# A change to a kernel

A Trainium2 kernel in raw Bass. Each change is traced through the code before it is run; then its result is given, and at the end why.

## The inputs

From the reference program:

~~~python
kernel_name = 'mk_dlrm_tower_d1_rec_r8_49f18b'
~~~

The reference program's inputs, by name, type and shape:

~~~text
r_dense_features: float32 [2048, 128]
ids: int32 [2048, 26]
tbl_0: float32 [125000, 128]
tbl_1: float32 [12500, 128]
tbl_2: float32 [1250, 128]
tbl_3: float32 [1250, 128]
tbl_4: float32 [1250, 128]
tbl_5: float32 [1000, 128]
tbl_6: float32 [1000, 128]
tbl_7: float32 [12500, 128]
tbl_8: float32 [12500, 128]
tbl_9: float32 [1250, 128]
tbl_10: float32 [12500, 128]
tbl_11: float32 [1250, 128]
tbl_12: float32 [1000, 128]
tbl_13: float32 [12500, 128]
tbl_14: float32 [1000, 128]
tbl_15: float32 [12500, 128]
tbl_16: float32 [12500, 128]
tbl_17: float32 [1250, 128]
tbl_18: float32 [12500, 128]
tbl_19: float32 [1250, 128]
tbl_20: float32 [1000, 128]
tbl_21: float32 [1000, 128]
tbl_22: float32 [1250, 128]
tbl_23: float32 [1000, 128]
tbl_24: float32 [1250, 128]
tbl_25: float32 [1250, 128]
W_top1: float32 [607, 512]
b_top1: float32 [512]
W_top2: float32 [512, 256]
b_top2: float32 [256]
W_top3: float32 [256, 1]
~~~

## The kernel

This version passes the check below.

~~~python
import concourse.bass as bass
from concourse import mybir
from contextlib import ExitStack
P = 128
def rectangles(n):
    room = -(-n * (n - 1) // 2 // P) * P
    for rows in range(n, 0, -1):
        found, j1, at = [], n, 0
        while j1 > 1:
            for r in range(min(rows, j1 - 1), 0, -1):
                rest = (j1 - r) * (j1 - r - 1) // 2
                left, step = j1 - r - 1, max(r - 1, 1)
                least = (left // step) * step * (step - 1) // 2
                if at + r * (j1 - 1) + rest + least <= room:
                    break
            found.append((j1 - r, j1, at))
            at += r * (j1 - 1)
            j1 -= r
        if at <= room:
            return found, room
    raise ValueError(n)
def chunk_rows(n_rows):
    return max(r for r in range(1, P + 1) if n_rows % r == 0)
def dlrm_tower(nc, cold_ids, hot_ids, dense, cold, hot, w_dense, w_pairs, b1, w2, b2, w3, out):
    fp32, fp32r, int32 = mybir.dt.float32, mybir.dt.float32r, mybir.dt.int32
    ACT, ALU = mybir.ActivationFunctionType, mybir.AluOpType
    B, D = dense.shape
    HOT = len(hot)
    N = 1 + len(cold) + HOT
    NC = 1 + len(cold)
    H1, H2 = w2.shape[1] * P, w2.shape[2]
    M1, M2 = H1 // P, H2 // P
    TILES = B // P
    SIDES = 2
    STEPS = TILES // SIDES
    SB = SIDES * P
    RECTANGLES, PLACES = rectangles(N)
    C = PLACES // P
    Q = 4
    GROUPS = [range(q, min(q + Q, NC)) for q in range(0, NC, Q)]
    S = 32
    R = chunk_rows(hot[0].shape[0])
    CH = [t.shape[0] // R for t in hot]
    assert all(t.shape[0] % R == 0 for t in hot)
    AHEAD = 2
    NSTAGE = 2
    OH = 3
    PER_VISIT = 512 // SB
    LOTS = [range(h, min(h + PER_VISIT, HOT)) for h in range(0, HOT, PER_VISIT)]
    NT = 3
    VISITS = [("T", side, q) for side in range(SIDES) for q in range(len(GROUPS))] \
        + [("hot", 0, m) for m in range(len(LOTS))]
    per_step = [len(range(k, len(VISITS), NT)) for k in range(NT)]
    before_loop = [0] * NT
    for n in range(len(VISITS) - len(LOTS), len(VISITS)):
        before_loop[n % NT] += 1
    def visit(i, what, side, q):
        n = VISITS.index((what, side, q))
        return n % NT, i * per_step[n % NT] + (before_loop[n % NT] + n // NT)
    def filled(i, side, q):
        n = VISITS.index(("T", side, q))
        return n % NT, i * len(range(n % NT, SIDES * len(GROUPS), NT)) + (n // NT + 1)
    def on_scalar(side, q):
        return side == 1 or q % 2 == 0
    BOTH, FIRST, SECOND = slice(0, SB), slice(0, P), slice(P, SB)
    ctx = ExitStack()
    with ctx:
        def sb(name, shape, dt=fp32):
            return ctx.enter_context(nc.sbuf_tensor(name, shape, dt))
        def pb(name):
            return ctx.enter_context(nc.psum_tensor(name, [P, 512], fp32))
        def sem(name):
            return ctx.enter_context(nc.semaphore(name))
        idx = [sb(f"idx{s}", [P, NC - 1], int32) for s in range(SIDES)]
        rows = [sb(f"rows{s}", [P, NC, D]) for s in range(SIDES)]
        featT = [sb(f"featT{s}", [P, P * N + S]) for s in range(SIDES)]
        square = sb("square", [P, N - 1, S])
        pairs = sb("pairs", [P, PLACES])
        pairsT = [sb(f"pairsT_{x}", [P, C, SB], fp32r) for x in ("high", "low")]
        denseT = [sb(f"denseT_{x}", [P, SB], fp32r) for x in ("high", "low")]
        hid1 = sb("hid1", [P, M1, SB])
        hid1_parts = [sb(f"hid1_{x}", [P, M1, SB], fp32r) for x in ("high", "low")]
        hid2 = sb("hid2", [P, M2, SB])
        ident = sb("ident", [P, P])
        row_no_int = sb("row_no_int", [P, max(CH)], int32)
        row_no = sb("row_no", [P, max(CH)])
        ids_wide = sb("ids_wide", [P, HOT, SB], int32)
        onehot = [sb(f"onehot{o}", [P, max(CH), SB], fp32r) for o in range(OH)]
        table = [[sb(f"table{h}_{x}", [P, CH[h], D], fp32r) for x in ("high", "low")] for h in range(HOT)]
        wd = [sb(f"wd_{x}", [P, H1], fp32r) for x in ("high", "low")]
        wp = [sb(f"wp_{x}", [P, C, H1], fp32r) for x in ("high", "low")]
        STAGE = max(2 * H1, max(CH) * D, M1 * H2, -(-B // NSTAGE))
        stages = sb("stages", [P, NSTAGE * STAGE])
        stage = [stages[:, s * STAGE:(s + 1) * STAGE] for s in range(NSTAGE)]
        y_row = stages[0:1, 0:B]
        wd_sum = hid2[:, :, :].rearrange("p m b -> p (m b)")[:, 0:H1]
        w2s = [sb(f"w2_{x}", [P, M1, H2], fp32r) for x in ("high", "low")]
        w3s = sb("w3s", [P, M2])
        b1s = sb("b1s", [P, M1])
        b2s = sb("b2s", [P, M2])
        bankT = [pb(f"bankT{k}") for k in range(NT)]
        gram = ctx.enter_context(nc.psum_tensor("gram", [P, S, S], fp32))
        bankZ = pb("bankZ")
        bankH = [pb(f"bankH{k}") for k in range(2)]
        idx_loaded = [sem(f"idx_loaded{s}") for s in range(SIDES)]
        gathers_begun = sem("gathers_begun")
        dense_loaded = [sem(f"dense_loaded{s}") for s in range(SIDES)]
        rows_loaded = [[sem(f"rows_loaded{s}_{q}") for q in range(len(GROUPS))] for s in range(SIDES)]
        rows_used = [sem(f"rows_used{s}") for s in range(SIDES)]
        bankT_full = [sem(f"bankT_full{k}") for k in range(NT)]
        bankT_free = [sem(f"bankT_free{k}") for k in range(NT)]
        ident_zero = sem("ident_zero")
        ident_ready = sem("ident_ready")
        row_no_counted = sem("row_no_counted")
        row_no_ready = sem("row_no_ready")
        slack_ready = sem("slack_ready")
        small_loaded = sem("small_loaded")
        staged = [sem(f"staged{s}") for s in range(NSTAGE)]
        wd_summed = sem("wd_summed")
        high_ready = sem("high_ready")
        split_ready = sem("split_ready")
        ids_wide_loaded = sem("ids_wide_loaded")
        onehot_ready = sem("onehot_ready")
        onehot_used = sem("onehot_used")
        gram_full = sem("gram_full")
        square_ready = sem("square_ready")
        pairs_ready = sem("pairs_ready")
        bankZ_full = sem("bankZ_full")
        pairsT_high_ready = sem("pairsT_high_ready")
        pairsT_ready = sem("pairsT_ready")
        dense_high_ready = sem("dense_high_ready")
        denseT_ready = sem("denseT_ready")
        bankH_full = [sem(f"bankH_full{k}") for k in range(2)]
        hid1_full = sem("hid1_full")
        hid1_high_ready = sem("hid1_high_ready")
        hid1_ready = sem("hid1_ready")
        hid2_ready = sem("hid2_ready")
        y_taken = sem("y_taken")
        y_stored = sem("y_stored")
        ids_t = cold_ids.rearrange("(t p) f -> t p f", p=P)
        dense_t = dense.rearrange("(t p) d -> t p d", p=P)
        def staged_view(n, parts, width):
            return stage[n % NSTAGE][0:parts, 0:width]
        SPLITS = []
        for h in range(HOT):
            SPLITS.append((hot[h].rearrange("(c p) d -> p c d", p=R),
                           staged_view(len(SPLITS), R, CH[h] * D).rearrange("p (c d) -> p c d", d=D),
                           [table[h][x][0:R, :, :] for x in range(2)]))
        TABLES_SPLIT = len(SPLITS)
        for c in range(0, C, 2):
            m = min(2, C - c)
            SPLITS.append((w_pairs[:, c:c + m, :],
                           staged_view(len(SPLITS), P, m * H1).rearrange("p (c h) -> p c h", h=H1),
                           [wp[x][:, c:c + m, :] for x in range(2)]))
        SPLITS.append((w2, staged_view(len(SPLITS), P, M1 * H2).rearrange("p (c h) -> p c h", h=H2),
                       [w2s[x][:, :, :] for x in range(2)]))
        DENSE_STAGE = len(SPLITS)
        dense_parts = stage[DENSE_STAGE % NSTAGE][:, 0:2 * H1].rearrange("p (a h) -> p a h", a=2)
        block = ctx.enter_context(nc.Block())
        def by_sample(side):
            return featT[side][:, 0:P * N].rearrange("p (b n) -> p b n", n=N)
        def wait(eng, semaphore, value):
            if not isinstance(value, int) or value > 0:
                eng.wait_ge(semaphore, value)
        @block.sync
        def _(sp):
            def load_tile(i, side):
                t = i * SIDES + side
                sp.dma_start(idx[side][:, :], ids_t[bass.ds(t, 1), :, :].rearrange("a p f -> p (a f)"))\
                  .then_inc(idx_loaded[side], 16)
                sp.dma_start(rows[side][:, 0, :], dense_t[bass.ds(t, 1), :, :].rearrange("a p d -> p (a d)"))\
                  .then_inc(dense_loaded[side], 16)
            def load_ids_wide(i):
                sp.dma_start(ids_wide[:, :, :], hot_ids[:, bass.ds(i * SB, SB)].partition_broadcast(P))\
                  .then_inc(ids_wide_loaded, 16)
            load_tile(0, 0)
            for n in range(DENSE_STAGE + 1):
                wait(sp, split_ready, n - NSTAGE + 1)
                view, src = (SPLITS[n][1], SPLITS[n][0]) if n < DENSE_STAGE else (dense_parts, w_dense)
                sp.dma_start(view, src).then_inc(staged[n % NSTAGE], 16)
                if n == 0:
                    load_ids_wide(0)
                if n == NSTAGE - 1:
                    load_tile(0, 1)
            with sp.Fori(0, STEPS - 1) as i:
                sp.wait_ge(onehot_ready, (i + 1) * HOT)
                load_ids_wide(i + 1)
                for side in range(SIDES):
                    sp.wait_ge(rows_used[side], i + 1)
                    load_tile(i + 1, side)
            sp.wait_ge(y_taken, STEPS + 2)
            sp.dma_start(out.rearrange("b a -> a b"), y_row[:, :]).then_inc(y_stored, 16)
            sp.wait_ge(y_stored, 16)
        @block.gpsimd
        def _(pool):
            nc.gpsimd.memset(ident[:, :], 0.0).then_inc(ident_zero, 1)
            nc.gpsimd.iota(row_no_int[:, :], [[R, max(CH)]], base=0, channel_multiplier=1).then_inc(row_no_counted, 1)
            pool.wait_ge(ident_zero, 1)
            nc.gpsimd.affine_select(out=ident[:, :], in_=ident[:, :], compare_op=ALU.not_equal, fill=1.0,
                                    base=0, pattern=[[-1, P]], channel_multiplier=1).then_inc(ident_ready, 1)
            with pool.Fori(0, STEPS) as i:
                for side in range(SIDES):
                    pool.wait_ge(idx_loaded[side], i * 16 + 16)
                    nc.gpsimd.sem_inc(gathers_begun, 1)
                    for q, group in enumerate(GROUPS):
                        for slot in group:
                            if slot:
                                f = slot - 1
                                nc.gpsimd.indirect_dma_start(
                                    rows[side][:, slot, :], None, cold[f][:, :],
                                    bass.IndirectOffsetOnAxis(ap=idx[side][:, f:f + 1], axis=0),
                                ).then_inc(rows_loaded[side][q], 16)
        @block.tensor
        def _(pe):
            def hot_rows(i, m):
                k, before = visit(i, "hot", 0, m)
                wait(pe, bankT_free[k], before)
                for h in LOTS[m]:
                    pe.wait_ge(onehot_ready, (i + 1) * HOT + (h + 1))
                    o = bankT[k][:, (h - LOTS[m][0]) * SB:(h - LOTS[m][0] + 1) * SB]
                    hot1 = onehot[h % OH]
                    for c in range(CH[h]):
                        for x in range(2):
                            last = nc.tensor.matmul(o, table[h][x][0:R, c, :], hot1[0:R, c, :],
                                                    start=c == x == 0, stop=c == CH[h] - 1 and x == 1)
                    last.then_inc(onehot_used, 1)
            def transpose_group(i, side, q):
                k, before = visit(i, "T", side, q)
                gathered = len([slot for slot in GROUPS[q] if slot])
                pe.wait_ge(rows_loaded[side][q], i * (16 * gathered) + 16 * gathered)
                if q == 0:
                    pe.wait_ge(dense_loaded[side], i * 16 + 16)
                wait(pe, bankT_free[k], before)
                for n, slot in enumerate(GROUPS[q]):
                    last = nc.tensor.transpose(bankT[k][:, n * P:(n + 1) * P], rows[side][:, slot, :], ident[:, :])
                last.then_inc(bankT_full[k], 1)
            def products(i, side):
                upto = VISITS.index(("T", side, len(GROUPS) - 1))
                for k in range(NT):
                    pe.wait_ge(bankT_free[k], i * per_step[k] + (before_loop[k] + len(range(k, upto + 1, NT))))
                x = featT[side]
                for g in range(S):
                    for a in range(P // S):
                        at = (a * S + g) * N
                        last = nc.tensor.matmul(gram[a * S:(a + 1) * S, g, 0:N - 1], x[:, at:at + S],
                                                x[:, at + 1:at + N], start=True, stop=True)
                        if g == a == 0:
                            last.then_inc(rows_used[side], 1)
                last.then_inc(gram_full, 1)
            def transpose_pairs(i, side):
                pe.wait_ge(pairs_ready, i * SIDES + (side + 1))
                if side:
                    pe.wait_ge(pairsT_ready, i * SIDES + side)
                for c in range(C):
                    last = nc.tensor.transpose(bankZ[:, c * P:(c + 1) * P], pairs[:, c * P:(c + 1) * P], ident[:, :])
                last.then_inc(bankZ_full, 1)
            def layer1(n, cols, half):
                if half:
                    pe.wait_ge(y_taken, n + 1)
                for m in (2 * half, 2 * half + 1):
                    w, wide = slice(m * P, (m + 1) * P), cols.stop - cols.start
                    o = bankH[half][:, (m % 2) * wide:(m % 2 + 1) * wide]
                    blocks = [([wd[x][:, w] for x in range(2)], [denseT[x][:, cols] for x in range(2)])]
                    blocks += [([wp[x][:, c, w] for x in range(2)], [pairsT[x][:, c, cols] for x in range(2)])
                               for c in range(C)]
                    for b, (weight, value) in enumerate(blocks):
                        nc.tensor.matmul(o, weight[0], value[0], start=b == 0, stop=False)
                        nc.tensor.matmul(o, weight[0], value[1], start=False, stop=False)
                        last = nc.tensor.matmul(o, weight[1], value[0], start=False, stop=b == C)
                last.then_inc(bankH_full[half], 1)
            def layer2(n, cols):
                pe.wait_ge(hid1_ready, n * 2 + 2)
                wide = cols.stop - cols.start
                for m in range(M2):
                    o, w = bankH[0][:, m * wide:(m + 1) * wide], slice(m * P, (m + 1) * P)
                    for c in range(M1):
                        value = [hid1_parts[x][:, c, cols] for x in range(2)]
                        nc.tensor.matmul(o, w2s[0][:, c, w], value[0], start=c == 0, stop=False)
                        nc.tensor.matmul(o, w2s[0][:, c, w], value[1], start=False, stop=False)
                        last = nc.tensor.matmul(o, w2s[1][:, c, w], value[0], start=False, stop=c == M1 - 1)
                last.then_inc(bankH_full[0], 1)
            def layer3(n, cols):
                pe.wait_ge(hid2_ready, n + 1)
                for c in range(M2):
                    last = nc.tensor.matmul(bankH[1][0:1, 0:cols.stop - cols.start], w3s[:, c:c + 1],
                                            hid2[:, c, cols], start=c == 0, stop=c == M2 - 1)
                last.then_inc(bankH_full[1], 1)
            def step(i, first=False, last=False):
                def second_tile(groups):
                    for q in groups:
                        transpose_group(i, 1, q)
                for q in range(len(GROUPS)):
                    transpose_group(i, 0, q)
                if not first:
                    pe.wait_ge(pairsT_ready, i * SIDES)
                    pe.wait_ge(denseT_ready, i * SIDES)
                    layer1(i - 1, BOTH, 0)
                    layer1(i - 1, BOTH, 1)
                products(i, 0)
                if not last:
                    second_tile(range(len(GROUPS)))
                    transpose_pairs(i, 0)
                if not first:
                    layer2(i - 1, BOTH)
                if last:
                    transpose_pairs(i, 0)
                    layer3(i - 1, BOTH)
                    second_tile(range(len(GROUPS)))
                    pe.wait_ge(pairsT_ready, i * SIDES + 1)
                    pe.wait_ge(denseT_ready, i * SIDES + 1)
                    layer1(i, FIRST, 0)
                    products(i, 1)
                    layer1(i, FIRST, 1)
                    transpose_pairs(i, 1)
                    layer2(i, FIRST)
                    layer3(i, FIRST)
                    return
                products(i, 1)
                if not first:
                    layer3(i - 1, BOTH)
                for m in range(len(LOTS)):
                    if m == 2:
                        transpose_pairs(i, 1)
                    hot_rows(i, m)
            for side in range(SIDES):
                pe.wait_ge(slack_ready, side + 1)
            for m in range(len(LOTS)):
                hot_rows(-1, m)
            pe.wait_ge(ident_ready, 1)
            step(0, first=True)
            pe.wait_ge(split_ready, len(SPLITS) + 1)
            pe.wait_ge(small_loaded, 3 * 16)
            with pe.Fori(1, STEPS - 1) as i:
                step(i)
            step(STEPS - 1, last=True)
            pe.wait_ge(pairsT_ready, STEPS * SIDES)
            pe.wait_ge(denseT_ready, STEPS * SIDES)
            layer1(STEPS, SECOND, 0)
            layer1(STEPS, SECOND, 1)
            layer2(STEPS, SECOND)
            layer3(STEPS, SECOND)
        def copy_group(i, eng, copy, side, q):
            k, count = filled(i, side, q)
            eng.wait_ge(bankT_full[k], count)
            group = GROUPS[q]
            src = bankT[k][:, 0:len(group) * P].rearrange("p (n b) -> p n b", b=P)
            dst = by_sample(side)[:, :, group[0]:group[-1] + 1].rearrange("p b n -> p n b")
            copy(dst, src).then_inc(bankT_free[k], 1)
        @block.scalar
        def _(act):
            nc.scalar.sem_inc(y_taken, 1)
            for dst, src in ((w3s[:, :], w3), (b1s[:, :], b1), (b2s[:, :], b2)):
                act.dma_start(dst, src).then_inc(small_loaded, 16)
            def high(n, source, part):
                act.wait_ge(staged[n % NSTAGE], (n // NSTAGE + 1) * 16)
                nc.scalar.copy(part, source).then_inc(high_ready, 1)
            def copy_hot(i, m):
                k, _ = visit(i, "hot", 0, m)
                act.wait_ge(onehot_used, (i + 1) * HOT + (LOTS[m][-1] + 1))
                lot, first = LOTS[m], NC + LOTS[m][0]
                src = bankT[k][:, 0:len(lot) * SB].rearrange("p (n s b) -> p n s b", s=SIDES, b=P)
                for side in range(SIDES):
                    last = nc.scalar.copy(by_sample(side)[:, :, first:first + len(lot)].rearrange("p b n -> p n b"),
                                          src[:, :, side, :])
                last.then_inc(bankT_free[k], 1)
            def pairs_high(i, side):
                act.wait_ge(bankZ_full, i * SIDES + (side + 1))
                nc.scalar.copy(pairsT[0][:, :, side * P:(side + 1) * P],
                               bankZ[:, 0:C * P].rearrange("p (c b) -> p c b", b=P)).then_inc(pairsT_high_ready, 1)
            def hidden1(n, cols):
                wide = cols.stop - cols.start
                for half in range(2):
                    act.wait_ge(bankH_full[half], n * 2 + 1)
                    for m in (2 * half, 2 * half + 1):
                        last = nc.scalar.activation(hid1[:, m, cols], bankH[half][:, (m % 2) * wide:(m % 2 + 1) * wide],
                                                    ACT.Relu, bias=b1s[:, m:m + 1])
                    last.then_inc(hid1_full, 1)
            def hidden2(n, cols):
                wide = cols.stop - cols.start
                act.wait_ge(bankH_full[0], n * 2 + 2)
                for m in range(M2):
                    last = nc.scalar.activation(hid2[:, m, cols], bankH[0][:, m * wide:(m + 1) * wide],
                                                ACT.Relu, bias=b2s[:, m:m + 1])
                last.then_inc(hid2_ready, 1)
            def result(n, start, wide):
                act.wait_ge(bankH_full[1], n * 2 + 2)
                nc.scalar.copy(y_row[:, bass.ds(start, wide)], bankH[1][0:1, 0:wide]).then_inc(y_taken, 1)
            def step(i, first=False, last=False):
                def copy_groups(side, groups):
                    for q in groups:
                        if on_scalar(side, q):
                            copy_group(i, act, nc.scalar.copy, side, q)
                copy_groups(0, range(len(GROUPS)))
                if not first:
                    hidden1(i - 1, BOTH)
                if not last:
                    copy_groups(1, range(len(GROUPS)))
                    pairs_high(i, 0)
                if not first:
                    hidden2(i - 1, BOTH)
                if last:
                    pairs_high(i, 0)
                    result(i - 1, (i - 1) * SB, SB)
                    copy_groups(1, range(len(GROUPS)))
                    hidden1(i, FIRST)
                    pairs_high(i, 1)
                    hidden2(i, FIRST)
                    result(i, i * SB, P)
                    return
                if not first:
                    result(i - 1, (i - 1) * SB, SB)
                for m in range(len(LOTS)):
                    if m == 2:
                        pairs_high(i, 1)
                    copy_hot(i, m)
            for h in range(HOT):
                high(h, SPLITS[h][1], SPLITS[h][2][0])
                if h >= AHEAD and (h - AHEAD) % PER_VISIT == PER_VISIT - 1:
                    copy_hot(-1, (h - AHEAD) // PER_VISIT)
                    copied = (h - AHEAD) // PER_VISIT + 1
            for n, (_, view, parts) in enumerate(SPLITS[TABLES_SPLIT:], TABLES_SPLIT):
                high(n, view, parts[0])
            for m in range(copied, len(LOTS)):
                copy_hot(-1, m)
            act.wait_ge(wd_summed, 1)
            nc.scalar.copy(wd[0][:, :], wd_sum[:, :]).then_inc(high_ready, 1)
            act.wait_ge(small_loaded, 3 * 16)
            step(0, first=True)
            with act.Fori(1, STEPS - 1) as i:
                step(i)
            step(STEPS - 1, last=True)
            hidden1(STEPS, SECOND)
            hidden2(STEPS, SECOND)
            result(STEPS, STEPS * SB - P, P)
        @block.vector
        def _(dve):
            def low(n, source, parts):
                dve.wait_ge(high_ready, n + 1)
                nc.vector.tensor_tensor(parts[1], source, parts[0].bitcast(fp32), ALU.subtract)\
                  .then_inc(split_ready, 1)
            def onehots(i, h):
                if h == 0:
                    dve.wait_ge(ids_wide_loaded, i * 16 + 32)
                wait(dve, onehot_used, (i + 1) * HOT + (h - OH + 1))
                for c in range(CH[h]):
                    last = nc.vector.tensor_scalar(onehot[h % OH][0:R, c, :], ids_wide[0:R, h, :],
                                                   row_no[0:R, c:c + 1], None, ALU.is_equal)
                last.then_inc(onehot_ready, 1)
            def dense_parts_of(i, side):
                k, before = visit(i, "T", side, 0)
                dve.wait_ge(bankT_free[k], before + 1)
                source, mine = by_sample(side)[:, :, 0], slice(side * P, (side + 1) * P)
                nc.vector.tensor_copy(denseT[0][:, mine], source).then_inc(dense_high_ready, 1)
                dve.wait_ge(dense_high_ready, i * SIDES + (side + 1))
                nc.vector.tensor_tensor(denseT[1][:, mine], source, denseT[0][:, mine].bitcast(fp32),
                                        ALU.subtract).then_inc(denseT_ready, 1)
            def triangle(i, side):
                dve.wait_ge(gram_full, i * SIDES + (side + 1))
                nc.vector.transpose(square[:, :, :], gram[:, :, 0:N - 1].rearrange("p g j -> p j g"))\
                  .then_inc(square_ready, 1)
                dve.wait_ge(square_ready, i * SIDES + (side + 1))
                for j0, j1, at in RECTANGLES:
                    width = j1 - 1
                    last = nc.vector.tensor_copy(
                        pairs[:, at:at + (j1 - j0) * width].rearrange("p (j i) -> p j i", i=width),
                        square[:, j0 - 1:j1 - 1, 0:width])
                last.then_inc(pairs_ready, 1)
            def pairs_low(i, side):
                dve.wait_ge(pairsT_high_ready, i * SIDES + (side + 1))
                mine = slice(side * P, (side + 1) * P)
                nc.vector.tensor_tensor(pairsT[1][:, :, mine], bankZ[:, 0:C * P].rearrange("p (c b) -> p c b", b=P),
                                        pairsT[0][:, :, mine].bitcast(fp32), ALU.subtract).then_inc(pairsT_ready, 1)
            def hidden1_parts(n, cols, half):
                dve.wait_ge(hid1_full, n * 2 + (half + 1))
                source = hid1[:, 2 * half:2 * half + 2, cols]
                parts = [hid1_parts[x][:, 2 * half:2 * half + 2, cols] for x in range(2)]
                nc.vector.tensor_copy(parts[0], source).then_inc(hid1_high_ready, 1)
                dve.wait_ge(hid1_high_ready, n * 2 + (half + 1))
                nc.vector.tensor_tensor(parts[1], source, parts[0].bitcast(fp32), ALU.subtract)\
                  .then_inc(hid1_ready, 1)
            def step(i, first=False, last=False):
                def make(*which):
                    if not last:
                        for h in which:
                            onehots(i, h)
                for side in range(SIDES):
                    for q in range(len(GROUPS)):
                        if not on_scalar(side, q):
                            copy_group(i, dve, nc.vector.tensor_copy, side, q)
                    if side == 0:
                        make(*range(OH))
                        if not first:
                            hidden1_parts(i - 1, BOTH, 0)
                            hidden1_parts(i - 1, BOTH, 1)
                        triangle(i, 0)
                        pairs_low(i, 0)
                        dense_parts_of(i, 0)
                dense_parts_of(i, 1)
                if last:
                    hidden1_parts(i, FIRST, 0)
                triangle(i, 1)
                if last:
                    hidden1_parts(i, FIRST, 1)
                make(*range(OH, HOT))
                pairs_low(i, 1)
            for side in range(SIDES):
                nc.vector.memset(featT[side][:, P * N:P * N + S], 0.0).then_inc(slack_ready, 1)
            dve.wait_ge(row_no_counted, 1)
            nc.vector.tensor_copy(row_no[:, :], row_no_int[:, :]).then_inc(row_no_ready, 1)
            dve.wait_ge(row_no_ready, 1)
            for h in range(HOT):
                _, view, parts = SPLITS[h]
                low(h, view, parts)
                dve.wait_ge(split_ready, h + 1)
                onehots(-1, h)
            for n, (_, view, parts) in enumerate(SPLITS[TABLES_SPLIT:], TABLES_SPLIT):
                low(n, view, parts)
            dve.wait_ge(staged[DENSE_STAGE % NSTAGE], (DENSE_STAGE // NSTAGE + 1) * 16)
            nc.vector.tensor_tensor(wd_sum[:, :], dense_parts[:, 0, :], dense_parts[:, 1, :], ALU.add)\
              .then_inc(wd_summed, 1)
            low(DENSE_STAGE, wd_sum[:, :], [wd[x][:, :] for x in range(2)])
            step(0, first=True)
            with dve.Fori(1, STEPS - 1) as i:
                step(i)
            step(STEPS - 1, last=True)
            for half in range(2):
                hidden1_parts(STEPS, SECOND, half)
N_TABLES = 26
N_HOT = 7
def kernel(**inputs):
    import numpy as _np
    import concourse.bacc as _bacc
    from concourse import mybir as _mybir
    from concourse.bass_utils import run_bass_kernel_spmd as _run
    dense, ids = _np.asarray(inputs["r_dense_features"]), _np.asarray(inputs["ids"])
    tables = [_np.asarray(inputs[f"tbl_{f}"]) for f in range(N_TABLES)]
    w1, w2, w3 = (_np.asarray(inputs[n]) for n in ("W_top1", "W_top2", "W_top3"))
    d, n, h1, h2 = dense.shape[1], N_TABLES + 1, w1.shape[1], w2.shape[1]
    by_size = sorted(range(N_TABLES), key=lambda f: len(tables[f]))
    hot, cold = sorted(by_size[:N_HOT]), sorted(by_size[N_HOT:])
    feature = [0] + [1 + f for f in cold + hot]
    found, places = rectangles(n)
    w_pairs = _np.zeros((places, h1), w1.dtype)
    row = {}
    for i in range(n):
        for j in range(i + 1, n):
            row[i, j] = d + len(row)
    for j0, j1, at in found:
        for j in range(j0, j1):
            for i in range(j):
                pair = tuple(sorted((feature[i], feature[j])))
                w_pairs[at + (j - j0) * (j1 - 1) + i] = w1[row[pair]]
    w_pairs = w_pairs.reshape(-1, P, h1).transpose(1, 0, 2)
    w_dense = _np.stack([w1[0:d], w1[d + len(row):]], axis=1)
    arrays = {
        "cold_ids": ids[:, cold], "hot_ids": ids[:, hot].T, "dense": dense,
        **{f"tbl_{f}": tables[f] for f in range(N_TABLES)},
        "w_dense": w_dense, "w_pairs": w_pairs,
        "b1": _np.asarray(inputs["b_top1"]).reshape(-1, P).T,
        "w2": w2.reshape(-1, P, h2).transpose(1, 0, 2),
        "b2": _np.asarray(inputs["b_top2"]).reshape(-1, P).T,
        "w3": w3.reshape(-1, P).T,
    }
    nc = _bacc.Bacc("TRN2", target_bir_lowering=False, num_devices=1)
    given = {k: _np.ascontiguousarray(a) for k, a in arrays.items()}
    ap = {k: nc.dram_tensor(f"in_{k}", a.shape, _mybir.dt.from_np(a.dtype), kind="ExternalInput").ap()
          for k, a in given.items()}
    out = nc.dram_tensor("out_y", (dense.shape[0], 1), _mybir.dt.float32, kind="ExternalOutput").ap()
    dlrm_tower(nc, ap["cold_ids"], ap["hot_ids"], ap["dense"], [ap[f"tbl_{f}"] for f in cold],
               [ap[f"tbl_{f}"] for f in hot], ap["w_dense"], ap["w_pairs"],
               ap["b1"], ap["w2"], ap["b2"], ap["w3"], out)
    r = _run(nc, [{f"in_{k}": a for k, a in given.items()}], core_ids=[0])
    return r.results[0]["out_y"]
~~~

## The check

Each version is built for the chip and then run in the instruction-level simulator with its race detector on. The run must end, and the outputs must be finite and agree with the reference within bounds. A version can fail by a data race, a semaphore race, a deadlock, NaN or inf, wrong values, a read of memory that it has not written, or a refusal by the build. The simulator fills memory that was never written with NaN and refuses most reads of bytes that still belong to an earlier tile. The race detector takes semaphore waits and drains, with what follows from them, as order. Queue order serves between TensorE's matmuls and transposes, except in the row-tile case below; on another engine it does not order a compute instruction's write after an earlier compute instruction's read, whatever the distance. It also counts as data races, when nothing orders them, two engines on one PSUM bank and 32-partition quadrant, reads included; two matmuls from different row tiles of one tiling mode into one bank and quadrant; and two Pool instructions in which different Q7 cores both read or both write the same 16 partitions, the cores being counted from each operand's start partition. A wait on an engine's compute instruction covers its earlier compute instructions. Most reads of SBUF or PSUM bytes last written under another tensor's name are refused, padding included.

## Change 1, to the kernel above

~~~diff
--- before.py
+++ after.py
@@ -62,7 +62,6 @@
         return n % NT, i * len(range(n % NT, SIDES * len(GROUPS), NT)) + (n // NT + 1)
     def on_scalar(side, q):
         return side == 1 or q % 2 == 0
-    BOTH, FIRST, SECOND = slice(0, SB), slice(0, P), slice(P, SB)
     ctx = ExitStack()
     with ctx:
         def sb(name, shape, dt=fp32):
@@ -188,7 +187,7 @@
                 for side in range(SIDES):
                     sp.wait_ge(rows_used[side], i + 1)
                     load_tile(i + 1, side)
-            sp.wait_ge(y_taken, STEPS + 2)
+            sp.wait_ge(y_taken, STEPS + 1)
             sp.dma_start(out.rearrange("b a -> a b"), y_row[:, :]).then_inc(y_stored, 16)
             sp.wait_ge(y_stored, 16)
         @block.gpsimd
@@ -254,70 +253,60 @@
                 for c in range(C):
                     last = nc.tensor.transpose(bankZ[:, c * P:(c + 1) * P], pairs[:, c * P:(c + 1) * P], ident[:, :])
                 last.then_inc(bankZ_full, 1)
-            def layer1(n, cols, half):
-                if half:
-                    pe.wait_ge(y_taken, n + 1)
-                for m in (2 * half, 2 * half + 1):
-                    w, wide = slice(m * P, (m + 1) * P), cols.stop - cols.start
-                    o = bankH[half][:, (m % 2) * wide:(m % 2 + 1) * wide]
-                    blocks = [([wd[x][:, w] for x in range(2)], [denseT[x][:, cols] for x in range(2)])]
-                    blocks += [([wp[x][:, c, w] for x in range(2)], [pairsT[x][:, c, cols] for x in range(2)])
-                               for c in range(C)]
-                    for b, (weight, value) in enumerate(blocks):
-                        nc.tensor.matmul(o, weight[0], value[0], start=b == 0, stop=False)
-                        nc.tensor.matmul(o, weight[0], value[1], start=False, stop=False)
-                        last = nc.tensor.matmul(o, weight[1], value[0], start=False, stop=b == C)
-                last.then_inc(bankH_full[half], 1)
-            def layer2(n, cols):
-                pe.wait_ge(hid1_ready, n * 2 + 2)
-                wide = cols.stop - cols.start
+            def layer1(i):
+                pe.wait_ge(pairsT_ready, i * SIDES + SIDES)
+                pe.wait_ge(denseT_ready, i * SIDES + SIDES)
+                for half in range(2):
+                    if half:
+                        pe.wait_ge(y_taken, i + 1)
+                    for m in (2 * half, 2 * half + 1):
+                        w = slice(m * P, (m + 1) * P)
+                        o = bankH[half][:, (m % 2) * SB:(m % 2 + 1) * SB]
+                        blocks = [([wd[x][:, w] for x in range(2)], [denseT[x][:, :] for x in range(2)])]
+                        blocks += [([wp[x][:, c, w] for x in range(2)], [pairsT[x][:, c, :] for x in range(2)])
+                                   for c in range(C)]
+                        for b, (weight, value) in enumerate(blocks):
+                            nc.tensor.matmul(o, weight[0], value[0], start=b == 0, stop=False)
+                            nc.tensor.matmul(o, weight[0], value[1], start=False, stop=False)
+                            last = nc.tensor.matmul(o, weight[1], value[0], start=False, stop=b == C)
+                    last.then_inc(bankH_full[half], 1)
+            def layer2(i):
                 for m in range(M2):
-                    o, w = bankH[0][:, m * wide:(m + 1) * wide], slice(m * P, (m + 1) * P)
+                    o, w = bankH[0][:, m * SB:(m + 1) * SB], slice(m * P, (m + 1) * P)
                     for c in range(M1):
-                        value = [hid1_parts[x][:, c, cols] for x in range(2)]
+                        if m == 0 and c % 2 == 0:
+                            pe.wait_ge(hid1_ready, i * 2 + (c // 2 + 1))
+                        value = [hid1_parts[x][:, c, :] for x in range(2)]
                         nc.tensor.matmul(o, w2s[0][:, c, w], value[0], start=c == 0, stop=False)
                         nc.tensor.matmul(o, w2s[0][:, c, w], value[1], start=False, stop=False)
                         last = nc.tensor.matmul(o, w2s[1][:, c, w], value[0], start=False, stop=c == M1 - 1)
                 last.then_inc(bankH_full[0], 1)
-            def layer3(n, cols):
-                pe.wait_ge(hid2_ready, n + 1)
+            def layer3(i):
+                pe.wait_ge(hid2_ready, i + 1)
                 for c in range(M2):
-                    last = nc.tensor.matmul(bankH[1][0:1, 0:cols.stop - cols.start], w3s[:, c:c + 1],
-                                            hid2[:, c, cols], start=c == 0, stop=c == M2 - 1)
+                    last = nc.tensor.matmul(bankH[1][0:1, 0:SB], w3s[:, c:c + 1], hid2[:, c, :],
+                                            start=c == 0, stop=c == M2 - 1)
                 last.then_inc(bankH_full[1], 1)
             def step(i, first=False, last=False):
-                def second_tile(groups):
-                    for q in groups:
-                        transpose_group(i, 1, q)
                 for q in range(len(GROUPS)):
                     transpose_group(i, 0, q)
                 if not first:
-                    pe.wait_ge(pairsT_ready, i * SIDES)
-                    pe.wait_ge(denseT_ready, i * SIDES)
-                    layer1(i - 1, BOTH, 0)
-                    layer1(i - 1, BOTH, 1)
+                    layer1(i - 1)
                 products(i, 0)
-                if not last:
-                    second_tile(range(len(GROUPS)))
-                    transpose_pairs(i, 0)
+                for q in range(len(GROUPS)):
+                    transpose_group(i, 1, q)
+                transpose_pairs(i, 0)
+                if last:
+                    products(i, 1)
+                    layer2(i - 1)
+                    transpose_pairs(i, 1)
+                    layer3(i - 1)
+                    return
                 if not first:
-                    layer2(i - 1, BOTH)
-                if last:
-                    transpose_pairs(i, 0)
-                    layer3(i - 1, BOTH)
-                    second_tile(range(len(GROUPS)))
-                    pe.wait_ge(pairsT_ready, i * SIDES + 1)
-                    pe.wait_ge(denseT_ready, i * SIDES + 1)
-                    layer1(i, FIRST, 0)
-                    products(i, 1)
-                    layer1(i, FIRST, 1)
-                    transpose_pairs(i, 1)
-                    layer2(i, FIRST)
-                    layer3(i, FIRST)
-                    return
+                    layer2(i - 1)
                 products(i, 1)
                 if not first:
-                    layer3(i - 1, BOTH)
+                    layer3(i - 1)
                 for m in range(len(LOTS)):
                     if m == 2:
                         transpose_pairs(i, 1)
@@ -333,12 +322,9 @@
             with pe.Fori(1, STEPS - 1) as i:
                 step(i)
             step(STEPS - 1, last=True)
-            pe.wait_ge(pairsT_ready, STEPS * SIDES)
-            pe.wait_ge(denseT_ready, STEPS * SIDES)
-            layer1(STEPS, SECOND, 0)
-            layer1(STEPS, SECOND, 1)
-            layer2(STEPS, SECOND)
-            layer3(STEPS, SECOND)
+            layer1(STEPS - 1)
+            layer2(STEPS - 1)
+            layer3(STEPS - 1)
         def copy_group(i, eng, copy, side, q):
             k, count = filled(i, side, q)
             eng.wait_ge(bankT_full[k], count)
@@ -367,48 +353,47 @@
                 act.wait_ge(bankZ_full, i * SIDES + (side + 1))
                 nc.scalar.copy(pairsT[0][:, :, side * P:(side + 1) * P],
                                bankZ[:, 0:C * P].rearrange("p (c b) -> p c b", b=P)).then_inc(pairsT_high_ready, 1)
-            def hidden1(n, cols):
-                wide = cols.stop - cols.start
+            def hidden1(i):
                 for half in range(2):
-                    act.wait_ge(bankH_full[half], n * 2 + 1)
+                    act.wait_ge(bankH_full[half], i * 2 + 1)
                     for m in (2 * half, 2 * half + 1):
-                        last = nc.scalar.activation(hid1[:, m, cols], bankH[half][:, (m % 2) * wide:(m % 2 + 1) * wide],
+                        last = nc.scalar.activation(hid1[:, m, :], bankH[half][:, (m % 2) * SB:(m % 2 + 1) * SB],
                                                     ACT.Relu, bias=b1s[:, m:m + 1])
                     last.then_inc(hid1_full, 1)
-            def hidden2(n, cols):
-                wide = cols.stop - cols.start
-                act.wait_ge(bankH_full[0], n * 2 + 2)
+            def hidden2(i):
+                act.wait_ge(bankH_full[0], i * 2 + 2)
                 for m in range(M2):
-                    last = nc.scalar.activation(hid2[:, m, cols], bankH[0][:, m * wide:(m + 1) * wide],
+                    last = nc.scalar.activation(hid2[:, m, :], bankH[0][:, m * SB:(m + 1) * SB],
                                                 ACT.Relu, bias=b2s[:, m:m + 1])
                 last.then_inc(hid2_ready, 1)
-            def result(n, start, wide):
-                act.wait_ge(bankH_full[1], n * 2 + 2)
-                nc.scalar.copy(y_row[:, bass.ds(start, wide)], bankH[1][0:1, 0:wide]).then_inc(y_taken, 1)
+            def result(i):
+                act.wait_ge(bankH_full[1], i * 2 + 2)
+                nc.scalar.copy(y_row[:, bass.ds(i * SB, SB)], bankH[1][0:1, 0:SB]).then_inc(y_taken, 1)
+            def weights_high():
+                for n in range(TABLES_SPLIT, DENSE_STAGE):
+                    high(n, SPLITS[n][1], SPLITS[n][2][0])
+                act.wait_ge(wd_summed, 1)
+                nc.scalar.copy(wd[0][:, :], wd_sum).then_inc(high_ready, 1)
             def step(i, first=False, last=False):
-                def copy_groups(side, groups):
-                    for q in groups:
-                        if on_scalar(side, q):
-                            copy_group(i, act, nc.scalar.copy, side, q)
-                copy_groups(0, range(len(GROUPS)))
+                for q in range(len(GROUPS)):
+                    if on_scalar(0, q):
+                        copy_group(i, act, nc.scalar.copy, 0, q)
+                if first:
+                    weights_high()
+                else:
+                    hidden1(i - 1)
+                for q in range(len(GROUPS)):
+                    if on_scalar(1, q):
+                        copy_group(i, act, nc.scalar.copy, 1, q)
+                pairs_high(i, 0)
                 if not first:
-                    hidden1(i - 1, BOTH)
-                if not last:
-                    copy_groups(1, range(len(GROUPS)))
-                    pairs_high(i, 0)
-                if not first:
-                    hidden2(i - 1, BOTH)
+                    hidden2(i - 1)
                 if last:
-                    pairs_high(i, 0)
-                    result(i - 1, (i - 1) * SB, SB)
-                    copy_groups(1, range(len(GROUPS)))
-                    hidden1(i, FIRST)
                     pairs_high(i, 1)
-                    hidden2(i, FIRST)
-                    result(i, i * SB, P)
+                    result(i - 1)
                     return
                 if not first:
-                    result(i - 1, (i - 1) * SB, SB)
+                    result(i - 1)
                 for m in range(len(LOTS)):
                     if m == 2:
                         pairs_high(i, 1)
@@ -418,20 +403,16 @@
                 if h >= AHEAD and (h - AHEAD) % PER_VISIT == PER_VISIT - 1:
                     copy_hot(-1, (h - AHEAD) // PER_VISIT)
                     copied = (h - AHEAD) // PER_VISIT + 1
-            for n, (_, view, parts) in enumerate(SPLITS[TABLES_SPLIT:], TABLES_SPLIT):
-                high(n, view, parts[0])
             for m in range(copied, len(LOTS)):
                 copy_hot(-1, m)
-            act.wait_ge(wd_summed, 1)
-            nc.scalar.copy(wd[0][:, :], wd_sum[:, :]).then_inc(high_ready, 1)
             act.wait_ge(small_loaded, 3 * 16)
             step(0, first=True)
             with act.Fori(1, STEPS - 1) as i:
                 step(i)
             step(STEPS - 1, last=True)
-            hidden1(STEPS, SECOND)
-            hidden2(STEPS, SECOND)
-            result(STEPS, STEPS * SB - P, P)
+            hidden1(STEPS - 1)
+            hidden2(STEPS - 1)
+            result(STEPS - 1)
         @block.vector
         def _(dve):
             def low(n, source, parts):
@@ -470,14 +451,22 @@
                 mine = slice(side * P, (side + 1) * P)
                 nc.vector.tensor_tensor(pairsT[1][:, :, mine], bankZ[:, 0:C * P].rearrange("p (c b) -> p c b", b=P),
                                         pairsT[0][:, :, mine].bitcast(fp32), ALU.subtract).then_inc(pairsT_ready, 1)
-            def hidden1_parts(n, cols, half):
-                dve.wait_ge(hid1_full, n * 2 + (half + 1))
-                source = hid1[:, 2 * half:2 * half + 2, cols]
-                parts = [hid1_parts[x][:, 2 * half:2 * half + 2, cols] for x in range(2)]
-                nc.vector.tensor_copy(parts[0], source).then_inc(hid1_high_ready, 1)
-                dve.wait_ge(hid1_high_ready, n * 2 + (half + 1))
-                nc.vector.tensor_tensor(parts[1], source, parts[0].bitcast(fp32), ALU.subtract)\
-                  .then_inc(hid1_ready, 1)
+            def split_hidden1(i):
+                for half in range(2):
+                    dve.wait_ge(hid1_full, i * 2 + (half + 1))
+                    source = hid1[:, 2 * half:2 * half + 2, :]
+                    parts = [hid1_parts[x][:, 2 * half:2 * half + 2, :] for x in range(2)]
+                    nc.vector.tensor_copy(parts[0], source).then_inc(hid1_high_ready, 1)
+                    dve.wait_ge(hid1_high_ready, i * 2 + (half + 1))
+                    nc.vector.tensor_tensor(parts[1], source, parts[0].bitcast(fp32), ALU.subtract)\
+                      .then_inc(hid1_ready, 1)
+            def weights_low():
+                for n in range(TABLES_SPLIT, DENSE_STAGE):
+                    low(n, SPLITS[n][1], SPLITS[n][2])
+                dve.wait_ge(staged[DENSE_STAGE % NSTAGE], (DENSE_STAGE // NSTAGE + 1) * 16)
+                nc.vector.tensor_tensor(wd_sum, dense_parts[:, 0, :], dense_parts[:, 1, :], ALU.add)\
+                  .then_inc(wd_summed, 1)
+                low(DENSE_STAGE, wd_sum, [wd[x][:, :] for x in range(2)])
             def step(i, first=False, last=False):
                 def make(*which):
                     if not last:
@@ -489,18 +478,15 @@
                             copy_group(i, dve, nc.vector.tensor_copy, side, q)
                     if side == 0:
                         make(*range(OH))
-                        if not first:
-                            hidden1_parts(i - 1, BOTH, 0)
-                            hidden1_parts(i - 1, BOTH, 1)
+                        if first:
+                            weights_low()
+                        else:
+                            split_hidden1(i - 1)
                         triangle(i, 0)
                         pairs_low(i, 0)
                         dense_parts_of(i, 0)
                 dense_parts_of(i, 1)
-                if last:
-                    hidden1_parts(i, FIRST, 0)
                 triangle(i, 1)
-                if last:
-                    hidden1_parts(i, FIRST, 1)
                 make(*range(OH, HOT))
                 pairs_low(i, 1)
             for side in range(SIDES):
@@ -513,18 +499,11 @@
                 low(h, view, parts)
                 dve.wait_ge(split_ready, h + 1)
                 onehots(-1, h)
-            for n, (_, view, parts) in enumerate(SPLITS[TABLES_SPLIT:], TABLES_SPLIT):
-                low(n, view, parts)
-            dve.wait_ge(staged[DENSE_STAGE % NSTAGE], (DENSE_STAGE // NSTAGE + 1) * 16)
-            nc.vector.tensor_tensor(wd_sum[:, :], dense_parts[:, 0, :], dense_parts[:, 1, :], ALU.add)\
-              .then_inc(wd_summed, 1)
-            low(DENSE_STAGE, wd_sum[:, :], [wd[x][:, :] for x in range(2)])
             step(0, first=True)
             with dve.Fori(1, STEPS - 1) as i:
                 step(i)
             step(STEPS - 1, last=True)
-            for half in range(2):
-                hidden1_parts(STEPS, SECOND, half)
+            split_hidden1(STEPS - 1)
 N_TABLES = 26
 N_HOT = 7
 def kernel(**inputs):
~~~

### Trace

1. The hunks in diff order.
- `BOTH, FIRST, SECOND` goes.
- SP's last wait on `y_taken` drops from `STEPS + 2` to `STEPS + 1`.
- TensorE: `layer1/2/3` lose their column slices and always cover SB columns. The `pairsT_ready` and `denseT_ready` waits move inside `layer1`. `layer2` waits on `hid1_ready` by halves. The last step is reordered, and a whole-width tail `layer1(STEPS - 1)` follows. Banks: `bankH[0]`, `bankH[1]`, `bankZ`, `gram`, `bankT`.
- ScalarE: `hidden1/2` and `result` are whole-width. The high halves of the weights move from the preamble into `weights_high()`, inside step 0 after the side 0 group copies.
- VectorE: `split_hidden1` replaces `hidden1_parts`. The low halves move from the preamble into `weights_low()`, inside step 0 after `make(*range(OH))`. Semaphores: `split_ready`, `high_ready`, `wd_summed`, `staged`. Buffers: `stages`, `wp`, `w2s`, `wd`, and `hid2` by way of `wd_sum`.

2. Sizes. N = 27, HOT = 7, NC = 20, so GROUPS has 5 entries and SB = 256. PER_VISIT = 2 gives LOTS of 2, 2, 2 and 1. The 351 pairs round up to PLACES = 384, so C = 3. SPLITS holds 7 tables, then `w_pairs` at c = 0 and c = 2, then `w2`: 10 entries. TABLES_SPLIT = 7 and DENSE_STAGE = 10.

3. `y_taken`. ScalarE increments it once at the start and once per `result`. Results now run for 0..STEPS-1, so the total is STEPS + 1 and SP's new wait matches. `layer1(i)` waits for `i + 1`: for i = 0 that is the starting 1, and for i = 1 it is 2, after `result(0)`. This orders the read of `bankH[1]` before its next write. The count closes.

4. `bankH` counts. Per i, `bankH_full[0]` rises by one in layer1 and one in layer2; `bankH_full[1]` rises by one in layer1 half 1 and one in layer3. ScalarE's waits 2i+1 and 2i+2 fit these. `layer2` overwrites `bankH[0]` after `hid1_ready >= 2i + 1`. That follows `hid1_full`, incremented by the later of the two activations that read `bankH[0]`. So the bank is free by the line `pe.wait_ge(hid1_ready, i * 2 + (c // 2 + 1))`, and half 1 of `hid1_parts` is covered at c = 2.

5. The moved weight splitting, first on SP. Its preamble loop is `for n in range(DENSE_STAGE + 1): wait(sp, split_ready, n - NSTAGE + 1)`, with NSTAGE = 2:
- n = 0, 1: no wait.
- n = 7: `split_ready >= 6`.
- n = 8: `split_ready >= 7`.
- n = 9: `split_ready >= 8`.
- n = 10: `split_ready >= 9`.

Only `low` increments `split_ready`. The VectorE preamble now runs `low` for h = 0..6 only, so the value stops at 7 until `weights_low()` runs. SP therefore issues n = 8 and stands at n = 9 until `low(7, ...)` has completed.

6. What SP has issued by then. `load_ids_wide(0)` went out at n = 0 and brings `ids_wide_loaded` to 16. `load_tile(0, 0)` and `load_tile(0, 1)` are also out. `load_ids_wide(i + 1)` with i = 0 sits in `sp.Fori`, after the whole staging loop, so SP has not reached it.

7. VectorE up to `weights_low()`. The preamble's `onehots(-1, h)` waits for `i * 16 + 32` = 16 at h = 0, which the first load meets. Next comes `step(0, first=True)`. Side 0 copies groups q = 1 and q = 3, since `on_scalar(0, q)` holds for even q. Can those copies finish? They need the TensorE transposes, hence `rows_loaded` and `dense_loaded` for tile 0, and free `bankT` banks. ScalarE now runs `copy_hot(-1, 2)` and `copy_hot(-1, 3)` before step 0, and its copies of q = 0, 2, 4 precede `weights_high()`. So the banks do turn over, and both copies complete.

8. The next VectorE line is `make(*range(OH))`, with `last` False, so it calls `onehots(0, 0)`. That executes `dve.wait_ge(ids_wide_loaded, i * 16 + 32)` with i = 0, a wait for 32. The value is 16. Could any other DMA raise it? `ids_wide_loaded` is incremented only in `load_ids_wide`, which only SP calls: once at n = 0, and otherwise inside `sp.Fori`. The missing 16 lies behind SP's n = 9.

9. Does anything break this cycle? SP at n = 9 needs `split_ready >= 8`, which is `low(7)`. `low(7)` stands in `weights_low()`, behind `onehots(0, 0)` on VectorE, as the text order in `step` shows: `make(*range(OH))`, then `if first: weights_low()`. `onehots(0, 0)` needs `load_ids_wide(1)`, behind n = 9 on SP. Each engine runs its own instruction stream, and a wait holds back what follows it there, so neither proceeds. In the old code the `low` calls for n = 7..10 stood before `step(0)`, so the staging loop drained before VectorE asked for the second ids load.

10. The other engines at that point. ScalarE does `high(7)` and `high(8)`, since `staged[1]` and `staged[0]` get their fills at n = 7 and n = 8. At `high(9)` it needs `staged[1] >= 80`, the DMA at n = 9, and it stops. TensorE runs `products(0, 0)` after the bank copies, then stops in the side 1 transposes for lack of freed banks. The gathers of step 0 on Pool go on and do not help. Nothing left can increment `split_ready`.

11. Could a race be met before the stop? The n = 8 DMA writes stage 0 after `split_ready >= 7`, which covers `low(6)`. `low(6)` itself waited on `high_ready >= 7`, so both readers of stage 0 are done. `wd_sum` on `hid2` and `y_row` on `stages` are not reached. The onehot slots and `row_no` keep their old order. Nothing is found here.

12. Legality of the new operands. `nc.scalar.copy(wd[0][:, :], wd_sum)` uses the same view without the extra slice, still an access pattern, and the matmul widths of 256 are unchanged for `BOTH`. No build refusal appears.

13. Forecast. The counters of the layers agree, but step 0 on VectorE waits for the second `ids_wide` load before it releases the staging loop, which SP must finish before issuing that load. The cycle is the same on every schedule and is met in the first step. The run should stop with SP at n = 9 and VectorE at `ids_wide_loaded >= 32`.

Verdict before the run: it deadlocks (chance of passing: 2 in 100).

### Result

The version deadlocked.

~~~text
DeadlockException: Deadlock detected!
simulate(): machine quiescent with 25 timeline(s) still parked — deadlock:
  core 0 I-141: parked on SemWait { wait: SyncWait { sync_type: semaphore, id: 100, ant_name: Some("idx_loaded0"), wait_mode: sem_ge_reg, wait_value: None, wait_reg: Some("Pool_tmp_138") }, receive_overhead_ns: 8 }
  core 0 I-1991: parked on SemWait { wait: SyncWait { sync_type: semaphore, id: 130, ant_name: Some("staged1"), wait_mode: sem_ge_imm, wait_value: Some(80), wait_reg: None }, receive_overhead_ns: 8 }
  core 0 I-2254: parked on SemWait { wait: SyncWait { sync_type: semaphore, id: 134, ant_name: Some("ids_wide_loaded"), wait_mode: sem_ge_imm, wait_value: Some(32), wait_reg: None }, receive_overhead_ns: 11 }
[cut]
~~~

## Trying a fix

Steps 5 to 9 found it: `ids_wide_loaded` is parked at 32 and `staged1` at 80, the fill n = 9. The cut message leaves the `split_ready` line out. `weights_low()` must precede `make(*range(OH))`, which keeps the splitting inside step 0.

~~~diff
--- before.py
+++ after.py
@@ -478,8 +478,8 @@
                             copy_group(i, dve, nc.vector.tensor_copy, side, q)
                     if side == 0:
-                        make(*range(OH))
                         if first:
                             weights_low()
-                        else:
+                        make(*range(OH))
+                        if not first:
                             split_hidden1(i - 1)
                         triangle(i, 0)
~~~

`low(7)` and `low(8)` now release n = 9 and n = 10, so SP reaches `load_ids_wide(1)`, whose `onehot_ready >= 7` the preamble meets. `weights_high()` needs only side 0 copies and these splits, so no new cycle appears. The reordered last step runs for the first time and could hide a race on `bankH`, `gram` or `hid2`; the waits on `hid1_ready`, `pairs_ready` and `hid2_ready` appear to order them. Chance of passing: 92 in 100.

The patched version passed the check.

The run confirms that the cycle is gone and the reordered last step is clean in the check; the patched version was not run on a chip. The patch cures the fault, and gives up making the first `OH` one-hots of step 0 ahead of the weight splitting. "must precede" is too strong: SP could issue `load_ids_wide(1)` before its n = 9 wait. "needs only side 0 copies and these splits" is false: `weights_high()` also waits on `staged` and `wd_summed`.

## Why change 1 failed

The deciding rule comes from the code: the increment that a wait needs must not depend, through any chain of waits, on work that stands behind that wait in the same engine's stream.

A chip would hang too (not run): the Trainium skill's "Debugging Trainium Hangs" lists unsatisfiable semaphore waits as a cause.

The trace in hindsight. The forecast was right, and steps 5 to 9 decided it. Step 10 also gave ScalarE's place, `staged[1] >= 80`, which the message confirms; its account of TensorE recounts correctly, with q = 3 of side 1 short of bank 2. SP's stop at n = 9 is not printed, but follows from the code and from `staged1` never reaching 80. The other doubts, on the layer counts, `bankH` reuse and operand legality, are closed by the code and by the patched version, which keeps those lines and passed.

To carry over. When work that frees a staging buffer is moved later on one engine, list every wait that now stands before it there, and check that none can be met only after the moved work has run, for example by a DMA that the issuing queue reaches only after its staging loop.
